# A change to a kernel

A Trainium2 kernel in raw Bass. Each change is traced through the code before it is run; then its result is given, and at the end why.

## The inputs

From the reference program:

~~~python
kernel_name = 'mk_perceiver_d1_seqx_r4_0f7a23'
~~~

The reference program's inputs, by name, type and shape:

~~~text
x: float32 [8, 64, 256]
ctx_1024: float32 [8, 1601, 256]
mask_BxSxS2_bf0: bool [8, 64, 1601]
L0_xattn_Wq: float32 [256, 256]
L0_xattn_bq: float32 [256]
L0_xattn_Wk: float32 [256, 256]
L0_xattn_bk: float32 [256]
L0_xattn_Wv: float32 [256, 256]
L0_xattn_bv: float32 [256]
L0_xattn_Wo: float32 [256, 256]
L0_xattn_bo: float32 [256]
L0_attn_Wq: float32 [16, 16, 256]
L0_attn_bq: float32 [16, 16]
L0_attn_Wk: float32 [16, 16, 256]
L0_attn_bk: float32 [16, 16]
L0_attn_Wv: float32 [16, 16, 256]
L0_attn_bv: float32 [16, 16]
L0_attn_Wo: float32 [256, 256]
L0_attn_bo: float32 [256]
L0_ffn_W_r: float32 [256, 256]
L0_ffn_W_k: float32 [256, 256]
L0_ffn_W_v: float32 [256, 256]
L0_ffn_mu_r: float32 [256]
L0_ffn_mu_k: float32 [256]
~~~

## The kernel

This version passes the check below. Parts that the changes do not touch are left out, as marked.

~~~python
import concourse.bass as bass
from concourse import mybir
from contextlib import ExitStack
F32 = mybir.dt.float32
F32R = mybir.dt.float32r
BF16 = mybir.dt.bfloat16
I32 = mybir.dt.int32
U8 = mybir.dt.uint8
ALU = mybir.AluOpType
ACT = mybir.ActivationFunctionType
AX = mybir.AxisListType
P = 128
C_ID, C_PAIR, C_HEAD, C_SIDE = 0, 128, 160, 168
CONSTS = 176
class Ring:
    def __init__(self, banks, filled, freed):
        self.banks, self.filled, self.freed = banks, filled, freed
        self.n = len(banks)
    def bank(self, u):
        return self.banks[u % self.n]
    def wait_free(self, eng, u):
        if u >= self.n:
            eng.wait_ge(self.freed[u % self.n], u // self.n)
    def wait_filled(self, eng, u):
        eng.wait_ge(self.filled[u % self.n], u // self.n + 1)
    def wait_taken(self, eng, us):
        last = {}
        for u in us:
            last[u % self.n] = max(u, last.get(u % self.n, 0))
        for n, u in last.items():
            eng.wait_ge(self.freed[n], u // self.n + 1)
# ... lines 32 to 34 left out
):
    B, LQ, D = x.shape
    LK = ctx.shape[1]
    H = 16
    DK = D // H
    DH = D // P
    G = H // 2
    PAIR = 2 * DK
    KT = -(-LK // P)
    KTAIL = LK - (KT - 1) * P
    KPAD = KT * P
    CH = 402
    NCH = 4
    KS = NCH * CH
    T = B * LQ
    TJ = T // P
    LAST = B - 1
    QSCALE = -1.0 / DK ** 0.5
    MASKED = 2.0 ** 60
    PADDED = 2.0 ** 100
    EPS = 1e-5
    RSQRT_SEED = 0x5F3759DF
    assert T % P == 0 and KS >= LK and CH % 2 == 0 and 2 * LQ == P
    PT_TILES = [range(0, 2), range(2, 6), range(6, 10), range(10, 13)]
    LAST_PT = len(PT_TILES) - 1
    NV = NC = (KT + 1) // 2
    CONTEXT_PARTS = [range(0, 3), range(3, NC)]
    NK = DH * NCH
    NW = 7
    def turns_of(*turns):
        return [[(item[0], int(item[1:] or 0)) for item in turn.split()] for turn in turns]
    HEAD = turns_of(
        "L C0 C1 C2 H0 C3 X0 X1 C4 C5 C6 Q0 Q1 K0 G K1 K2 K3 H1 F K4 K5 K6 K7 V0 S V1 M V2 E V3 V4 V5 V6",
    )[0]
    WORK_FIRST = turns_of(
# ... lines 70 to 78 left out
    WORK = turns_of(
# ... lines 80 to 88 left out
    WORK_LAST = turns_of(
# ... lines 90 to 96 left out
        "o0 P0 R P1 P2 P3 k2 b1 T A c1 y3 v1 d1 h3 p0 b2 x3",
    )
    TAIL = turns_of(
        "a2 o1 q3 k3 c2 d2 v2 p1 z0 a3 o2 z1 p2 b3 w5 z2 i2 c3 v3 d3 o3 r0 p3 r1 z3 f0 i3 r2 f1 r3 g0 f2 f3 "
        "g1 g2 g3"
    )[0]
    def plan():
        halves = {"A": 0, "R": 0, "T": 0}
        for b in range(B):
            for g in range(G):
                for kind, n in (WORK_FIRST if b == 0 else WORK if b < LAST else WORK_LAST)[g]:
                    if kind in halves:
                        n = halves[kind]
                        halves[kind] += 1
                    yield b, g, kind, n
    PLAN = list(plan())
    EARLY = TJ - 1
    HEADS = "ab"
    NO_BANK = "SMENRWhik"
    MOVE = {item: n for n, item in enumerate((b, g) for b, g, kind, n in PLAN if kind == "W")}
    BLK, NB = 32, P // 32
    MOVED = 16 * NB * NB
    def use_key(b, g, kind, n):
        if kind == "P":
            return kind, b, g, n
        if kind.islower():
            return kind, n
        if kind in "AT":
            return kind, n
        return ("K", b, n) if kind == "J" else (kind, b + 1 if kind in "CK" else b, n)
    PIECES = [range(0, 4), range(4, 8), range(8, 12), range(12, KT)]
    XQ = {item: n for n, item in enumerate([("X", 0), ("X", 1), ("Q", 0), ("Q", 1)])}
    ORDER = [(kind, 0, n) for kind, n in HEAD if kind in "CKV"] + [use_key(*item) for item in PLAN if item[2] not in NO_BANK]
    USE = {item: u for u, item in enumerate(ORDER)}
    HI_COUNT = {item: n + 1 for n, item in enumerate(i for i in ORDER if i[0] in "CK")}
    STEPS = [item[2:] for item in PLAN if item[2].islower()] + TAIL
    TUSE = {item: n for n, item in enumerate(i for i in TAIL if i[0] not in NO_BANK)}
    with ExitStack() as stack:
        def sb(name, shape, dt):
            return stack.enter_context(nc.sbuf_tensor(name, shape, dt))
        def sem(name):
            return stack.enter_context(nc.semaphore(name))
# ... lines 139 to 169 left out
        mv = sb("mv", [P, TJ, 2], F32)
        rstd = sb("rstd", [P, TJ], F32)
        newton = sb("newton", [P, 5, TJ], F32)
        newton_bits = sb("newton_bits", [P, 1, TJ], I32)
        sbv_col = sb("sbv_col", [P, 3, DH], F32)
        sbo_row = sb("sbo_row", [P, D], F32)
        mus = sb("mus", [P, 2, 2, DH], F32)
        ident = cst[:, C_ID:C_ID + P]
        pair_mask = cst[:, C_PAIR:C_PAIR + PAIR]
        head_mask = cst[:, C_HEAD:C_HEAD + H // DH]
# ... lines 180 to 186 left out
        def part(flat, at, *shape):
            size = 1
            for s in shape:
                size *= s
            v = flat[:, at:at + size]
            if len(shape) == 2:
                return v.rearrange("p (a b) -> p a b", b=shape[1])
            if len(shape) == 3:
                return v.rearrange("p (a b c) -> p a b c", b=shape[1], c=shape[2])
            return v.rearrange("p (a b c d) -> p a b c d", b=shape[1], c=shape[2], d=shape[3])
# ... lines 197 to 203 left out
        Q_TILE, Q_LO_TILE = 2560 // (KT * P), 4608 // (KT * P)
        score_banks = stack.enter_context(nc.psum_tensor("score_banks", [P, 4, 512], F32))
        scores_flat = score_banks[:, :, :].rearrange("p n c -> p (n c)")
        SCORE_CHUNKS = [(at, min(512, KS - at)) for at in range(0, KS, 512)]
        assert len(SCORE_CHUNKS) == 4
        RING = 4
        ring_banks = [stack.enter_context(nc.psum_tensor(f"ring{n}", [P, 512], F32)) for n in range(RING)]
        q_dram = nc.dram_tensor("q_pairs", (2, B, DH, P, P), F32, kind="Internal").ap()
# ... lines 212 to 216 left out
        small_loaded = sem("small_loaded")
# ... lines 218 to 230 left out
        pads_ready = sem("pads_ready")
# ... lines 232 to 247 left out
        blocks_moved = sem("blocks_moved")
        recip_step = sem("recip_step")
        pair_recip_ready = sem("pair_recip_ready")
        attended_ready = sem("attended_ready")
# ... lines 252 to 256 left out
        AT_DIAG = 3 * EARLY * D
        W_SIZE = DH * D
        IN_CONTEXT = {0: 0, 1: W_SIZE, 2: 2 * W_SIZE, 3: 3 * W_SIZE, 5: 4 * W_SIZE + EARLY * D}
        IN_KEYS = {4: 2 * KS, 6: 2 * KS + W_SIZE}
        def w_nat(n):
            return part(flat_c, IN_CONTEXT[n], DH, D) if n in IN_CONTEXT else part(flat_k, IN_KEYS[n], DH, D)
        def wT(n):
            return part(flat_s, n * W_SIZE, DH, D) if n < 3 else part(flat_c, (n - 3) * W_SIZE, DH, D)
        W_Q, W_K, W_V, W_O, W_FR, W_FK, W_FV = range(NW)
        HH = H // DH
        VW = DK + 1
        DIAG, HALF = 2 * DH * HH * LQ, DH * HH * LQ
        V2 = 2 * G * 2 * VW
        def rows_of(j, n, *shape):
            return part(flat_k, n * EARLY * D + j * D, *shape) if j < EARLY else part(flat_p, HALF + n * D, *shape)
        def xn2(j):
            return part(flat_c, 4 * DH * D + j * D, 1, D)[:, 0] if j < EARLY else part(flat_p, HALF + 3 * D, 1, D)[:, 0]
        def xnT2(j):
            return rows_of(j, 0, DH, P)
        def q2T(j):
            return rows_of(j, 1, DH, P)
        def k2T(j):
            return rows_of(j, 2, DH, P)
        def v2(j):
            return part(flat_s, 3 * DH * D, 2, G, 2 * VW) if j < EARLY else part(flat_p, HALF + 4 * D, 2, G, 2 * VW)
        def k2_diag(j):
            return part(flat_k, AT_DIAG, 2 * DH, HH, LQ) if j < EARLY else part(flat_pT, 0, 2 * DH, HH, LQ)
        def p2(j):
            return part(flat_k, AT_DIAG + DIAG, DH, HH, LQ) if j < EARLY else part(flat_p, 0, DH, HH, LQ)
        def p2T(j):
            return part(flat_k, AT_DIAG + DIAG + HALF, DH, 4, P) if j < EARLY else part(flat_pT, DIAG, DH, 4, P)
        o2, gate, kaT, xrT, xkT = xn2, xn2, xnT2, q2T, k2T
# ... lines 289 to 291 left out
        bias_added = sem("bias_added")
        p2_ready = [sem("p2_ready0"), sem("p2_ready1")]
        xn3_ready = sem("xn3_ready")
        scaled_ready = sem("scaled_ready")
        relu_ready = sem("relu_ready")
        ka_ready = sem("ka_ready")
        sum_ready = sem("sum_ready")
        def place(stage, j):
            return (ring, USE[stage, j]) if (stage, j) in USE else (tring, TUSE[stage, j])
        def wait_done(eng, stage, j):
            at, u = place(stage, j)
            at.wait_filled(eng, u)
        def wait_read(eng, *steps):
            for stage, j in steps:
                at, u = place(stage, j)
                at.wait_taken(eng, [u])
        def wait_before(eng, stage, j):
            if 0 < j < EARLY:
                wait_done(eng, stage, j - 1)
        def norm_tiles(stage, j):
            last = [n for kind, n in STEPS if kind == stage and n < j]
            return range(last[-1] + 1 if last else 0, j + 1)
        def wait_weights(eng, *ns):
            for n in ns:
                wait_done(eng, "w", n)
        max2 = sb("max2", [P, TJ, DH, HH], F32)
        recip2 = sb("recip2", [P, TJ, H], F32)
        def moved_T(slot):
            return probsT[:, slot].rearrange("p t c -> p (t c)").rearrange("p (r f) -> p r f", r=NB)
        def stack_keys(eng, half, done, pairs=range(4)):
            for p in pairs:
                g = 4 * half + p
                for n, which in enumerate((0, 0, 1)):
                    eng.dma_start(k_stack[n * PAIR:(n + 1) * PAIR, g, :].bitcast(F32),
                                  keysT[p * PAIR:(p + 1) * PAIR, which, half, :]).then_inc(done[g], 16)
        def load_late_w(eng, n):
            w = (sWq, sWk, sWv, sWo, fWr, fWk, fWv)[n]
            w = w.rearrange("h d e -> (h d) e") if len(w.shape) == 3 else w
            eng.dma_start(w_nat(n), w.rearrange("(t p) n -> p t n", p=P)).then_inc(tail_w_loaded[n], 16)
# ... lines 331 to 345 left out
        def wait_stacked(eng, g, b):
            if b == 0:
                eng.wait_ge(first_stacked[g], 96 if g == 1 else 48)
            else:
                eng.wait_ge(stacked[g], 48 * b)
        SMALL = 16 * 8
        PADS = 3
        block = stack.enter_context(nc.Block())
        @block.sync
        def _(sp):
            def load_mask(b):
                for h2 in range(2):
                    sp.dma_start(mask_b[h2 * LQ:(h2 + 1) * LQ, :], mask[b]).then_inc(mask_loaded, 16)
            def load_q(b, second, pairs=range(4), loaded=None):
                for n, which in enumerate((0, 1, 0)):
                    g = second * 4 + pairs[0]
                    sp.dma_start(q_stack[n * PAIR:(n + 1) * PAIR, g:g + len(pairs), :].bitcast(F32),
                                 q_dram[which, b, second].rearrange("(p r) c -> r p c", p=4)[:, pairs[0]:pairs[-1] + 1])\
                      .then_inc(loaded or (q_second_loaded if second else q_first_loaded), 16)
            def load_piece(n):
                tiles = PIECES[n]
                full = min(tiles[-1] + 1, KT - 1)
                if full > tiles[0]:
                    sp.dma_start(context[:, tiles[0]:full, :],
                                 ctx[0, tiles[0] * P:full * P, :].rearrange("(t p) d -> p t d", p=P)).then_inc(piece_loaded[n], 16)
                if full <= tiles[-1]:
                    sp.dma_start(context[0:KTAIL, KT - 1, :], ctx[0, (KT - 1) * P:LK, :]).then_inc(piece_loaded[n], 16)
            def load_w(n, w):
                sp.dma_start(w_raw[:, n], w.rearrange("(t p) n -> p t n", p=P)).then_inc(w_loaded[n], 16)
# ... lines 375 to 425 left out
        def _(pool):
            for n, v in enumerate((bq, bk, bv)):
                pool.dma_start(cols[:, n, :], v.rearrange("(t p) -> p t", p=P),
                               allow_slow_non_contiguous=True).then_inc(bias_loaded, 16)
            pool.memset(ctxT_hi[:, :, LK:KPAD].bitcast(F32), 0.0).then_inc(pads_ready, 1)
            pool.memset(ctxT_lo[:, :, LK:KPAD].bitcast(F32), 0.0).then_inc(pads_ready, 1)
            pool.memset(mask_add[:, LK:KS], PADDED).then_inc(pads_ready, 1)
            pool.wait_ge(cst_loaded, 16)
            pool.wait_ge(bias_loaded, 48)
# ... lines 435 to 439 left out
            pool.wait_ge(w_hi_ready, 2)
            nc.gpsimd.tensor_tensor(wv_lo[:, :, :], w_raw[:, 2], wv_hi[:, :, :], ALU.subtract).then_inc(wv_ready, 1)
            pool.wait_ge(mask_loaded, 32)
            pool.wait_ge(pads_ready, PADS)
# ... lines 444 to 448 left out
            def store_q(which, src, stored):
                for half in range(DH):
                    pool.dma_start(q_dram[which, 1:B, half].rearrange("b r c -> r b c"),
                                   src[:, half, 1:B].rearrange("p b a q -> p b (a q)")).then_inc(stored, 16)
# ... lines 453 to 473 left out
            for (b, g), n in MOVE.items():
                pool.wait_ge(blocks_ready, n + 1)
                ring.wait_filled(pool, USE["A", (b * G + g) // 4 - 1])
                for r in range(NB):
                    for s in range(NB):
                        pool.dma_start(moved_T(g % 4)[s * BLK:(s + 1) * BLK, r],
                                       blocks[r * BLK:(r + 1) * BLK, s * KPAD // NB:(s + 1) * KPAD // NB])\
                            .then_inc(blocks_moved, 16)
            def add_bias(j):
                pool.wait_ge(xn2_ready, j + 1)
                nc.gpsimd.tensor_tensor(xres[:, j, :], xres[:, j, :], sbo_row[:, :], ALU.add).then_inc(bias_added, 1)
            for j in range(EARLY):
                add_bias(j)
            for j in range(TJ):
                wait_read(pool, ("q", j))
                if j == 0:
                    wait_weights(pool, 4, 6)
                wait_before(pool, "b", j)
                if j == EARLY:
                    pool.wait_ge(attended_ready, 2 * B)
                for b2 in range(2):
                    nc.gpsimd.tensor_tensor(
                        k2_diag(j)[:, 2 + b2],
                        k2T(j)[:, 1, b2 * LQ:(b2 + 1) * LQ].unsqueeze(1).broadcast_to([P, HH, LQ]),
                        head_mask.unsqueeze(2).broadcast_to([P, HH, LQ]), ALU.mult).then_inc(diag_ready[1], 1)
                if j == EARLY - 1:
                    add_bias(TJ - 1)
        @block.scalar
        def _(act):
            def copy(dst, src):
                return nc.scalar.activation(dst, src, ACT.Copy)
            def context_hi(n, u):
                tiles = min(2, KT - 2 * n)
                width = P * tiles if n < NC - 1 else KTAIL
                ring.wait_filled(act, u)
                src = ring.bank(u)[:, :].rearrange("p (t k) -> p t k", t=DH)[:, :, 0:width]
                copy(ctxT_hi[:, :, 2 * n * P:2 * n * P + width], src).then_inc(hi_ready, 1)
            def keys_hi(n, u, b):
                half, c = divmod(n, NCH)
                ring.wait_filled(act, u)
                if c == 0 and b > 0:
                    for g in range(4 * half, 4 * half + 4):
                        wait_stacked(act, g, b - 1)
                nc.scalar.activation(keysT[:, 0, half, c * CH:(c + 1) * CH].bitcast(F32R), ring.bank(u)[:, 0:CH],
                                     ACT.Identity, bias=cols[:, 1, half:half + 1]).then_inc(hi_ready, 1)
            def exps(s):
                act.wait_ge(masked_ready, s + 1)
                g = s % G
                nc.scalar.activation(probs[:, g % 2, 0:KS], probs[:, g % 2, 0:KS], ACT.Exp,
                                     bias=xmin[:, g % 2:g % 2 + 1], scale=-1.0,
                                     accum_out=psums[:, g:g + 1]).then_inc(probs_ready, 1)
            def tail_part(stage, j):
                if stage in "yhkozig" or (stage == "q" and j < EARLY):
                    return
                at, u = place(stage, j)
                at.wait_filled(act, u)
                bank, freed = at.bank(u), at.freed[u % at.n]
                if stage == "w":
                    if j < 3:
                        act.wait_ge(blocks_moved, MOVED * len(MOVE))
                    else:
                        wait_weights(act, j - 3)
                    copy(wT(j)[:, :, :], bank[:, :].rearrange("p (t d) -> p t d", t=DH)).then_inc(freed, 1)
                elif stage == "x":
                    if j == 0:
                        for g in range(G):
                            wait_stacked(act, g, LAST)
                    copy(xnT2(j).rearrange("p t c -> p (t c)"), bank[:, 0:D]).then_inc(freed, 1)
                elif stage == "q":
                    for n, dst in enumerate((q2T, k2T)):
                        for half in range(DH):
                            c0 = (n * DH + half) * P
                            last = nc.scalar.activation(dst(j)[:, half], bank[:, c0:c0 + P], ACT.Identity,
                                                        bias=sbv_col[:, n, half:half + 1])
                    last.then_inc(freed, 1)
                elif stage == "v":
                    if j == 0:
                        act.wait_ge(blocks_moved, MOVED * len(MOVE))
                    wait_before(act, "o", j)
                    for h2 in range(2):
                        last = nc.scalar.activation(
                            v2(j)[:, :, :, h2 * VW:h2 * VW + DK].rearrange("p b g d -> p (b g) d"),
                            bank[:, :].rearrange("p (a h d) -> p a h d", h=2, d=DK)[:, :, h2, :],
                            ACT.Identity, scale=pair_mask[:, h2 * DK:h2 * DK + 1])
                    last.then_inc(freed, 1)
                elif stage in HEADS:
                    half = HEADS.index(stage)
                    at.wait_taken(act, [u])
                    rows = p2(j)[:, half]
                    nc.scalar.activation(rows, rows, ACT.Exp, scale=DK ** -0.5).then_inc(p2_ready[half], 1)
                elif stage in "cd":
                    wait_before(act, "o", j)
                    copy(p2T(j)[:, "cd".index(stage)], bank[:, :].rearrange("p (g c) -> p g c", c=P)).then_inc(freed, 1)
                elif stage == "p":
                    for half in range(DH):
                        last = nc.scalar.activation(attnT[:, half, j * P:(j + 1) * P], bank[:, half * P:(half + 1) * P],
                                                    ACT.Identity, bias=sbv_col[:, 2, half:half + 1])
                    last.then_inc(freed, 1)
                elif stage == "r":
                    for n, dst in ((0, xrT), (1, xkT)):
                        for half in range(DH):
                            last = nc.scalar.activation(dst(j)[:, half], bank[:, half * P:(half + 1) * P],
                                                        ACT.Copy, scale=mus[:, n, 0, half:half + 1])
                    last.then_inc(scaled_ready, 1)
                else:
                    keys = kaT(j).rearrange("p t c -> p (t c)")
                    nc.scalar.activation(keys, bank[:, 0:D], ACT.Relu).then_inc(relu_ready, 1)
                    nc.scalar.activation(gate(j), bank[:, D:2 * D], ACT.Tanh, scale=0.5).then_inc(freed, 1)
                    act.wait_ge(relu_ready, j + 1)
                    nc.scalar.activation(keys, keys, ACT.Square).then_inc(ka_ready, 1)
            for kind, n in HEAD:
                if kind == "C":
                    context_hi(n, USE["C", 0, n])
                elif kind == "K":
                    keys_hi(n, USE["K", 0, n], 0)
                elif kind == "X":
                    xq.wait_filled(act, XQ["X", n])
                    copy(xnT[:, n, :], xq.bank(XQ["X", n])).then_inc(xq.freed[XQ["X", n]], 1)
                elif kind == "H":
                    act.wait_ge(w_loaded[n + 1], 16)
                    copy((wk_hi, wv_hi)[n][:, :, :], w_raw[:, n + 1]).then_inc(w_hi_ready, 1)
                elif kind == "Q":
                    if n == 0:
# ... lines 597 to 643 left out
        def _(dve):
            steps = [0]
            def link(ins):
                steps[0] += 1
                ins.then_inc(dve_step, 1)
                dve.wait_ge(dve_step, steps[0])
            def layernorm(tiles, dst, ready):
# ... lines 651 to 654 left out
                for j in tiles:
                    last = nc.vector.bn_aggr(mv[:, j, :], stats[:, j, :])
                link(last)
                v = [newton[:, i, 0:n] for i in range(3)]
                y, t, bits = newton[:, 3, 0:n], newton[:, 4, 0:n], newton_bits[:, 0, 0:n]
                link(nc.vector.tensor_scalar(v[0], mv[:, j0:j0 + n, 1], EPS, None, ALU.add))
                nc.vector.tensor_scalar(v[1], v[0], 0.25, None, ALU.mult)
                nc.vector.tensor_scalar(v[2], v[0], 0.0625, None, ALU.mult)
                link(nc.vector.tensor_scalar(bits, v[0].bitcast(I32), 1, None, ALU.logical_shift_right))
                link(nc.vector.tensor_scalar(y.bitcast(I32), bits, -1, RSQRT_SEED, ALU.mult, ALU.add))
                for i in range(3):
                    if n == 1:
                        link(nc.vector.scalar_tensor_tensor(out=t, in0=y, scalar=v[i], in1=y, op0=ALU.mult, op1=ALU.mult))
                    else:
                        link(nc.vector.tensor_tensor(t, y, y, ALU.mult))
                        link(nc.vector.tensor_tensor(t, t, v[i], ALU.mult))
                    link(nc.vector.scalar_tensor_tensor(out=y, in0=t, scalar=-3.0, in1=y, op0=ALU.add, op1=ALU.mult))
                link(nc.vector.tensor_scalar(rstd[:, j0:j0 + n], y, -0.125, None, ALU.mult))
                for j in tiles:
                    nc.vector.tensor_scalar(dst(j), xres[:, j, :], mv[:, j, 0:1], rstd[:, j:j + 1],
                                            ALU.subtract, ALU.mult).then_inc(ready, 1)
            def tail_part(stage, j):
                if stage in "wxvcdpf":
                    return
                if stage in "hi":
                    tiles = norm_tiles(stage, j)
# ... lines 681 to 685 left out
                if stage == "k":
                    if j in (0, EARLY):
                        if j == 0:
                            wait_weights(dve, 4, 6)
                            dve.wait_ge(blocks_moved, MOVED * len(MOVE))
                        ones = v2(j).rearrange("p b g (h d) -> p (b g) h d", h=2)[:, :, :, DK]
                        nc.vector.tensor_copy(ones, pair_mask.rearrange("p (h d) -> p h d", h=2)[:, :, 0].unsqueeze(1)
                                              .broadcast_to([P, 2 * G, 2])).then_inc(ones_ready, 1)
                    wait_read(dve, ("q", j))
                    wait_before(dve, "a", j)
                    for b2 in range(2):
                        nc.vector.tensor_tensor(
                            k2_diag(j)[:, b2],
                            k2T(j)[:, 0, b2 * LQ:(b2 + 1) * LQ].unsqueeze(1).broadcast_to([P, HH, LQ]),
                            head_mask.unsqueeze(2).broadcast_to([P, HH, LQ]), ALU.mult).then_inc(diag_ready[0], 1)
                    return
                at, u = place(stage, j)
# ... lines 703 to 717 left out
                elif stage in HEADS:
# ... lines 719 to 722 left out
                    nc.vector.tensor_tensor(p2(j)[:, half], s,
                                            max2[:, j, half, :].unsqueeze(2).broadcast_to([P, HH, LQ]),
                                            ALU.subtract).then_inc(freed, 1)
                elif stage == "o":
                    o = bank[:, 0:G * 2 * VW].rearrange("p (h d) -> p h d", d=VW)
                    link(nc.vector.reciprocal(recip2[:, j, :], o[:, :, DK]))
                    nc.vector.tensor_tensor(o2(j).rearrange("p (h d) -> p h d", d=DK), o[:, :, 0:DK],
                                            recip2[:, j, :].unsqueeze(2).broadcast_to([P, H, DK]), ALU.mult).then_inc(freed, 1)
                elif stage == "r":
                    dve.wait_ge(scaled_ready, j + 1)
                    for n, dst in ((0, xrT), (1, xkT)):
                        for half in range(DH):
                            mixed = dst(j)[:, half].rearrange("p (b q) -> p b q", q=LQ)[:, :, 1:LQ]
                            before = bank[:, half * P:(half + 1) * P].rearrange("p (b q) -> p b q", q=LQ)[:, :, 0:LQ - 1]
                            last = nc.vector.scalar_tensor_tensor(
                                out=mixed, in0=before, scalar=mus[:, n, 1, half:half + 1], in1=mixed,
                                op0=ALU.mult, op1=ALU.add)
                    last.then_inc(freed, 1)
                else:
                    wait_read(dve, ("f", j))
                    nc.vector.scalar_tensor_tensor(out=gate(j), in0=gate(j), scalar=1.0, in1=bank[:, 0:D],
                                                   op0=ALU.add, op1=ALU.mult).then_inc(freed, 1)
                    at.wait_taken(dve, [u])
                    nc.vector.scalar_tensor_tensor(out=xres[:, j, :], in0=gate(j), scalar=0.5, in1=xres[:, j, :],
                                                   op0=ALU.mult, op1=ALU.add).then_inc(sum_ready, 1)
            def make_mask(b):
                dve.wait_ge(mask_loaded, (b + 1) * 32)
                dve.wait_ge(masked_ready, b * G)
                nc.vector.tensor_scalar(mask_add[:, 0:LK], mask_b[:, :], MASKED, None, ALU.mult).then_inc(mask_ready, 1)
                dve.wait_ge(mask_ready, b + 1)
            def context_lo(n, u, b):
                tiles = min(2, KT - 2 * n)
                width = P * tiles if n < NC - 1 else KTAIL
                dve.wait_ge(hi_ready, HI_COUNT["C", b, n])
                src = ring.bank(u)[:, :].rearrange("p (t k) -> p t k", t=DH)[:, :, 0:width]
                nc.vector.tensor_tensor(ctxT_lo[:, :, 2 * n * P:2 * n * P + width], src,
                                        ctxT_hi[:, :, 2 * n * P:2 * n * P + width], ALU.subtract)\
                    .then_inc(ring.freed[u % ring.n], 1)
            def keys_lo(n, u, b):
                half, c = divmod(n, NCH)
                dve.wait_ge(hi_ready, HI_COUNT["K", b, n])
                nc.vector.scalar_tensor_tensor(
                    out=keysT[:, 1, half, c * CH:(c + 1) * CH].bitcast(F32R), in0=ring.bank(u)[:, 0:CH],
                    scalar=cols[:, 1, half:half + 1], in1=keysT[:, 0, half, c * CH:(c + 1) * CH],
                    op0=ALU.add, op1=ALU.subtract).then_inc(ring.freed[u % ring.n], 1)
            def mask_scores(s):
                dve.wait_ge(scores_ready, s + 1)
                g = s % G
                if divmod(s - 2, G) in MOVE:
                    dve.wait_ge(blocks_ready, MOVE[divmod(s - 2, G)] + 1)
                nc.vector.tensor_tensor_reduce(
                    out=probs[:, g % 2, 0:KS], in0=scores_flat[:, 0:KS], in1=mask_add[:, :],
                    scale=1.0, scalar=3.0e38, op0=ALU.add, op1=ALU.min,
                    accum_out=xmin[:, g % 2:g % 2 + 1]).then_inc(masked_ready, 1)
            def take_values(n, u):
                tiles = min(2, KT - 2 * n)
                ring.wait_filled(dve, u)
                nc.vector.tensor_copy(values[:, 2 * n:2 * n + tiles, :],
                                      ring.bank(u)[:, 0:tiles * D].rearrange("p (t d) -> p t d", d=D))\
                    .then_inc(ring.freed[u % ring.n], 1)
            def q_lo(step, half, lo, hi):
                dve.wait_ge(q_hi_ready, step)
                flat = [v[:, half, lo:hi].rearrange("p b a q -> p (b a q)") for v in (q_pair, q_pair_hi, q_pair_lo)]
                return nc.vector.tensor_tensor(flat[2].bitcast(F32R), flat[0], flat[1], ALU.subtract)
# ... lines 787 to 817 left out
            for b, g, kind, n in PLAN:
                if kind == "M":
                    mask_scores(b * G + g + 1)
                elif kind == "W":
# ... lines 822 to 825 left out
                    else:
                        dve.wait_ge(blocks_moved, MOVED * MOVE[b, g])
                    nc.vector.transpose(blocks.rearrange("p (s t j) -> p t s j", s=NB, j=BLK),
                                        probs[:, g % 2, :].rearrange("p (t s i) -> p t s i", s=NB, i=BLK))\
                        .then_inc(blocks_ready, 1)
                elif kind == "N":
                    make_mask(b + 1)
                    if b == 0:
                        dve.wait_ge(small_loaded, SMALL)
                        nc.vector.tensor_scalar(mus[:, :, 1, :], mus[:, :, 0, :], -1.0, 1.0, ALU.mult, ALU.add)
                elif kind == "R":
                    dve.wait_ge(probs_ready, 4 * n + 4)
                    at = n % DH * 4
                    nc.vector.reciprocal(precip[:, :], psums[:, at:at + 4]).then_inc(recip_step, 1)
                    dve.wait_ge(recip_step, n + 1)
                    nc.vector.tensor_tensor(
                        pair_recip[:, :, :], precip[:, :].unsqueeze(2).broadcast_to([P, 4, PAIR]),
                        pair_mask.unsqueeze(1).broadcast_to([P, 4, PAIR]), ALU.mult).then_inc(pair_recip_ready, 1)
                elif kind == "A":
                    of, half = divmod(n, DH)
# ... lines 846 to 867 left out
        def _(pe):
            def transposes(dst, srcs):
                for n, src in enumerate(srcs):
                    rows, width = src.shape[0], src.shape[1]
                    last = nc.tensor.transpose(dst[0:width, n * P:n * P + rows], src, ident[0:rows, 0:rows])
                return last
            def accumulate(dst, terms):
                for n, (a, c) in enumerate(terms):
                    last = nc.tensor.matmul(dst, a, c, start=(n == 0), stop=(n == len(terms) - 1))
                return last
            def three_passes(dst, terms):
                terms = [t for ah, al, bh, bl in terms for t in ((ah, bh), (al, bh), (ah, bl))]
                for n, (a, c) in enumerate(terms):
                    last = nc.tensor.matmul(dst, a, c, start=(n == 0), stop=(n == len(terms) - 1))
                return last
# ... lines 883 to 899 left out
            def project_keys(n, u):
                half, c = divmod(n, NCH)
                ring.wait_free(pe, u)
                cs = slice(half * P, (half + 1) * P)
                ks = slice(c * CH, (c + 1) * CH)
                three_passes(ring.bank(u)[:, 0:CH],
                             [(wk_hi[:, t, cs], wk_lo[:, t, cs], ctxT_hi[:, t, ks], ctxT_lo[:, t, ks])
                              for t in range(DH)]).then_inc(ring.filled[u % ring.n], 1)
            def project_values(n, u):
                ring.wait_free(pe, u)
                for i, t in enumerate(range(2 * n, min(2 * n + 2, KT))):
                    ks = slice(t * P, (t + 1) * P)
                    last = three_passes(ring.bank(u)[:, i * D:(i + 1) * D],
                                        [(ctxT_hi[:, d, ks], ctxT_lo[:, d, ks], wv_hi[:, d, :], wv_lo[:, d, :])
                                         for d in range(DH)])
                last.then_inc(ring.filled[u % ring.n], 1)
            def project_output(j, bank, w):
                return accumulate(bank[:, 0:D], [(attnT[:, t, j * P:(j + 1) * P], w[:, t, :]) for t in range(DH)])
            def transpose_tokens(j, bank):
                return transposes(bank, [xn2(j)[:, half * P:(half + 1) * P] for half in range(DH)])
            def project_qk(j, bank):
                for n, w in enumerate((W_Q, W_K)):
                    for half in range(DH):
                        at = (n * DH + half) * P
                        last = accumulate(bank[:, at:at + P], [(wT(w)[:, t, half * P:(half + 1) * P], xnT2(j)[:, t])
                                                               for t in range(DH)])
                return last
            def scores(s):
                b, g = divmod(s, G)
                if s:
                    pe.wait_ge(masked_ready, s)
                if g % 4 == 0:
                    pe.wait_ge(q_second_loaded if g else q_first_loaded, (b + 1) * 48)
                wait_stacked(pe, g, b)
                for at, width in SCORE_CHUNKS:
                    last = nc.tensor.matmul(scores_flat[:, at:at + width], q_stack[:, g, :],
                                            k_stack[:, g, at:at + width], start=True, stop=True)
                last.then_inc(scores_ready, 1)
            def tail_part(stage, j):
# ... lines 939 to 953 left out
                elif stage == "y":
                    pe.wait_ge(attended_ready, 4 * (j + 1))
                    if j == 0:
                        pe.wait_ge(small_loaded, SMALL)
                    last = project_output(j, bank, wo)
                elif stage == "x":
# ... lines 960 to 963 left out
                    last = project_qk(j, bank)
                elif stage == "v":
                    wait_read(pe, ("w", W_V))
                    for b2 in range(2):
                        for t in range(DH):
                            for h2 in range(2):
                                last = nc.tensor.matmul(bank[h2 * LQ:(h2 + 1) * LQ, b2 * D:(b2 + 1) * D],
                                                        xnT2(j)[:, t, b2 * LQ:(b2 + 1) * LQ], wT(W_V)[:, t, :],
                                                        start=(t == 0), stop=(t == DH - 1), skip_group_check=True)
                elif stage in HEADS:
                    half = HEADS.index(stage)
                    wait_read(pe, ("q", j))
# ... lines 976 to 1000 left out
                    pe.wait_ge(xn3_ready, j + 1)
                    last = transpose_tokens(j, bank)
                elif stage == "f":
                    wait_read(pe, ("r", j), ("w", W_FK), ("w", W_FR))
                    for half in range(DH):
                        accumulate(bank[:, half * P:(half + 1) * P],
                                   [(wT(W_FK)[:, t, half * P:(half + 1) * P], xkT(j)[:, t]) for t in range(DH)])
                    last = accumulate(bank[:, D:2 * D], [(xrT(j)[:, t], wT(W_FR)[:, t, :]) for t in range(DH)])
                else:
                    pe.wait_ge(ka_ready, j + 1)
                    wait_read(pe, ("w", W_FV))
                    last = accumulate(bank[:, 0:D], [(kaT(j)[:, t], wT(W_FV)[:, t, :]) for t in range(DH)])
                last.then_inc(at.filled[u % at.n], 1)
            pe.wait_ge(cst_loaded, 16)
# ... lines 1015 to 1097 left out
_INS = ["x", "ctx_1024", "mask_BxSxS2_bf0",
# ... lines 1099 to 1103 left out
def shape_constants(np):
    c = np.zeros((P, CONSTS), np.float32)
    row = np.arange(P)
    c[:, C_ID:C_ID + P] = np.eye(P, dtype=np.float32)
    c[:, C_PAIR:C_PAIR + 32] = (row[:, None] // 64) == (np.arange(32)[None, :] // 16)
    c[:, C_HEAD:C_HEAD + 8] = (row[:, None] // 16) == np.arange(8)[None, :]
    c[:, C_SIDE:C_SIDE + 2] = (row[:, None] // 16) % 2 == np.arange(2)[None, :]
    return c
def kernel(**inputs):
# ... lines 1113 to 1118 left out
    for name in _INS:
        a = _np.ascontiguousarray(inputs[name])
        arrays[f"in_{name}_dram"] = a
        args.append(nc.dram_tensor(f"in_{name}_dram", a.shape, _mybir.dt.from_np(a.dtype), kind="ExternalInput").ap())
    a = shape_constants(_np)
    arrays["in_consts_dram"] = a
    args.append(nc.dram_tensor("in_consts_dram", a.shape, _mybir.dt.from_np(a.dtype), kind="ExternalInput").ap())
    args.append(nc.dram_tensor("out_0_dram", (8, 64, 256), _mybir.dt.float32, kind="ExternalOutput").ap())
# ... lines 1127 to 1130 left out
~~~

## The check

Each version is built for the chip and then run in the instruction-level simulator with its race detector on. The run must end, and the outputs must be finite and agree with the reference within bounds. A version can fail by a data race, a semaphore race, a deadlock, NaN or inf, wrong values, a read of memory that it has not written, or a refusal by the build. The simulator fills memory that was never written with NaN and refuses most reads of bytes that still belong to an earlier tile.

## Change 1, to the kernel above

~~~diff
--- before.py
+++ after.py
@@ -53,7 +53,7 @@
     MASKED = 2.0 ** 60
     PADDED = 2.0 ** 100
     EPS = 1e-5
-    RSQRT_SEED = 0x5F3759DF
+    RSQRT_SEED = 0x5F3759DF - (1 << 22) - (1 << 31)
     assert T % P == 0 and KS >= LK and CH % 2 == 0 and 2 * LQ == P
     PT_TILES = [range(0, 2), range(2, 6), range(6, 10), range(10, 13)]
     LAST_PT = len(PT_TILES) - 1
@@ -97,7 +97,7 @@
         "o0 P0 R P1 P2 P3 k2 b1 T A c1 y3 v1 d1 h3 p0 b2 x3",
     )
     TAIL = turns_of(
-        "a2 o1 q3 k3 c2 d2 v2 p1 z0 a3 o2 z1 p2 b3 w5 z2 i2 c3 v3 d3 o3 r0 p3 r1 z3 f0 i3 r2 f1 r3 g0 f2 f3 "
+        "a2 o1 q3 k3 c2 d2 v2 p1 z0 a3 o2 z1 p2 b3 w5 z2 i2 c3 v3 d3 o3 r0 p3 r1 z3 f0 e0 i3 r2 f1 e1 r3 g0 f2 e2 f3 e3 "
         "g1 g2 g3"
     )[0]
     def plan():
@@ -293,8 +293,8 @@
         p2_ready = [sem("p2_ready0"), sem("p2_ready1")]
         xn3_ready = sem("xn3_ready")
         scaled_ready = sem("scaled_ready")
-        relu_ready = sem("relu_ready")
-        ka_ready = sem("ka_ready")
+        mixed_ready = sem("mixed_ready")
+        v2_cleared = sem("v2_cleared")
         sum_ready = sem("sum_ready")
         def place(stage, j):
             return (ring, USE[stage, j]) if (stage, j) in USE else (tring, TUSE[stage, j])
@@ -482,15 +482,20 @@
             def add_bias(j):
                 pool.wait_ge(xn2_ready, j + 1)
                 nc.gpsimd.tensor_tensor(xres[:, j, :], xres[:, j, :], sbo_row[:, :], ALU.add).then_inc(bias_added, 1)
+            def clear_values(j):
+                nc.gpsimd.memset(v2(j), 0.0).then_inc(v2_cleared, 1)
+            pool.wait_ge(blocks_moved, MOVED * len(MOVE))
+            clear_values(0)
             for j in range(EARLY):
                 add_bias(j)
             for j in range(TJ):
+                if j == EARLY:
+                    pool.wait_ge(attended_ready, 2 * B)
+                    clear_values(j)
                 wait_read(pool, ("q", j))
                 if j == 0:
                     wait_weights(pool, 4, 6)
                 wait_before(pool, "b", j)
-                if j == EARLY:
-                    pool.wait_ge(attended_ready, 2 * B)
                 for b2 in range(2):
                     nc.gpsimd.tensor_tensor(
                         k2_diag(j)[:, 2 + b2],
@@ -523,7 +528,7 @@
                                      bias=xmin[:, g % 2:g % 2 + 1], scale=-1.0,
                                      accum_out=psums[:, g:g + 1]).then_inc(probs_ready, 1)
             def tail_part(stage, j):
-                if stage in "yhkozig" or (stage == "q" and j < EARLY):
+                if stage in "yhkozifg" or (stage == "q" and j < EARLY):
                     return
                 at, u = place(stage, j)
                 at.wait_filled(act, u)
@@ -547,14 +552,12 @@
                                                         bias=sbv_col[:, n, half:half + 1])
                     last.then_inc(freed, 1)
                 elif stage == "v":
-                    if j == 0:
-                        act.wait_ge(blocks_moved, MOVED * len(MOVE))
+                    act.wait_ge(v2_cleared, 1 + j // EARLY)
                     wait_before(act, "o", j)
-                    for h2 in range(2):
-                        last = nc.scalar.activation(
-                            v2(j)[:, :, :, h2 * VW:h2 * VW + DK].rearrange("p b g d -> p (b g) d"),
-                            bank[:, :].rearrange("p (a h d) -> p a h d", h=2, d=DK)[:, :, h2, :],
-                            ACT.Identity, scale=pair_mask[:, h2 * DK:h2 * DK + 1])
+                    for b2 in range(2):
+                        for h2 in range(2):
+                            last = copy(v2(j)[h2 * LQ:(h2 + 1) * LQ, b2, :, h2 * VW:h2 * VW + DK],
+                                        bank[b2 * LQ:(b2 + 1) * LQ, 0:D].rearrange("p (g h d) -> p g h d", h=2, d=DK)[:, :, h2, :])
                     last.then_inc(freed, 1)
                 elif stage in HEADS:
                     half = HEADS.index(stage)
@@ -570,17 +573,12 @@
                                                     ACT.Identity, bias=sbv_col[:, 2, half:half + 1])
                     last.then_inc(freed, 1)
                 elif stage == "r":
-                    for n, dst in ((0, xrT), (1, xkT)):
+                    for n, dst in ((1, xkT), (0, xrT)):
                         for half in range(DH):
-                            last = nc.scalar.activation(dst(j)[:, half], bank[:, half * P:(half + 1) * P],
-                                                        ACT.Copy, scale=mus[:, n, 0, half:half + 1])
-                    last.then_inc(scaled_ready, 1)
+                            nc.scalar.activation(dst(j)[:, half], bank[:, half * P:(half + 1) * P],
+                                                 ACT.Copy, scale=mus[:, n, 0, half:half + 1]).then_inc(scaled_ready, 1)
                 else:
-                    keys = kaT(j).rearrange("p t c -> p (t c)")
-                    nc.scalar.activation(keys, bank[:, 0:D], ACT.Relu).then_inc(relu_ready, 1)
-                    nc.scalar.activation(gate(j), bank[:, D:2 * D], ACT.Tanh, scale=0.5).then_inc(freed, 1)
-                    act.wait_ge(relu_ready, j + 1)
-                    nc.scalar.activation(keys, keys, ACT.Square).then_inc(ka_ready, 1)
+                    nc.scalar.activation(gate(j), bank[:, 0:D], ACT.Tanh, scale=0.5).then_inc(freed, 1)
             for kind, n in HEAD:
                 if kind == "C":
                     context_hi(n, USE["C", 0, n])
@@ -655,26 +653,23 @@
                 for j in tiles:
                     last = nc.vector.bn_aggr(mv[:, j, :], stats[:, j, :])
                 link(last)
-                v = [newton[:, i, 0:n] for i in range(3)]
-                y, t, bits = newton[:, 3, 0:n], newton[:, 4, 0:n], newton_bits[:, 0, 0:n]
-                link(nc.vector.tensor_scalar(v[0], mv[:, j0:j0 + n, 1], EPS, None, ALU.add))
-                nc.vector.tensor_scalar(v[1], v[0], 0.25, None, ALU.mult)
-                nc.vector.tensor_scalar(v[2], v[0], 0.0625, None, ALU.mult)
-                link(nc.vector.tensor_scalar(bits, v[0].bitcast(I32), 1, None, ALU.logical_shift_right))
+                v, y, t, bits = newton[:, 0, 0:n], newton[:, 3, 0:n], newton[:, 4, 0:n], newton_bits[:, 0, 0:n]
+                link(nc.vector.tensor_scalar(v, mv[:, j0:j0 + n, 1], EPS, 0.5, ALU.add, ALU.mult))
+                link(nc.vector.tensor_scalar(bits, v.bitcast(I32), 1, None, ALU.logical_shift_right))
                 link(nc.vector.tensor_scalar(y.bitcast(I32), bits, -1, RSQRT_SEED, ALU.mult, ALU.add))
                 for i in range(3):
                     if n == 1:
-                        link(nc.vector.scalar_tensor_tensor(out=t, in0=y, scalar=v[i], in1=y, op0=ALU.mult, op1=ALU.mult))
+                        link(nc.vector.scalar_tensor_tensor(out=t, in0=y, scalar=v, in1=y, op0=ALU.mult, op1=ALU.mult))
                     else:
                         link(nc.vector.tensor_tensor(t, y, y, ALU.mult))
-                        link(nc.vector.tensor_tensor(t, t, v[i], ALU.mult))
-                    link(nc.vector.scalar_tensor_tensor(out=y, in0=t, scalar=-3.0, in1=y, op0=ALU.add, op1=ALU.mult))
-                link(nc.vector.tensor_scalar(rstd[:, j0:j0 + n], y, -0.125, None, ALU.mult))
+                        link(nc.vector.tensor_tensor(t, t, v, ALU.mult))
+                    link(nc.vector.scalar_tensor_tensor(out=y if i < 2 else rstd[:, j0:j0 + n], in0=t, scalar=-1.5, in1=y,
+                                                        op0=ALU.add, op1=ALU.mult))
                 for j in tiles:
                     nc.vector.tensor_scalar(dst(j), xres[:, j, :], mv[:, j, 0:1], rstd[:, j:j + 1],
                                             ALU.subtract, ALU.mult).then_inc(ready, 1)
             def tail_part(stage, j):
-                if stage in "wxvcdpf":
+                if stage in "wxvcdpe":
                     return
                 if stage in "hi":
                     tiles = norm_tiles(stage, j)
@@ -687,7 +682,7 @@
                     if j in (0, EARLY):
                         if j == 0:
                             wait_weights(dve, 4, 6)
-                            dve.wait_ge(blocks_moved, MOVED * len(MOVE))
+                        dve.wait_ge(v2_cleared, 1 + j // EARLY)
                         ones = v2(j).rearrange("p b g (h d) -> p (b g) h d", h=2)[:, :, :, DK]
                         nc.vector.tensor_copy(ones, pair_mask.rearrange("p (h d) -> p h d", h=2)[:, :, 0].unsqueeze(1)
                                               .broadcast_to([P, 2 * G, 2])).then_inc(ones_ready, 1)
@@ -729,17 +724,23 @@
                     nc.vector.tensor_tensor(o2(j).rearrange("p (h d) -> p h d", d=DK), o[:, :, 0:DK],
                                             recip2[:, j, :].unsqueeze(2).broadcast_to([P, H, DK]), ALU.mult).then_inc(freed, 1)
                 elif stage == "r":
-                    dve.wait_ge(scaled_ready, j + 1)
-                    for n, dst in ((0, xrT), (1, xkT)):
+                    for n, dst in ((1, xkT), (0, xrT)):
                         for half in range(DH):
+                            dve.wait_ge(scaled_ready, 4 * j + 2 * (1 - n) + half + 1)
                             mixed = dst(j)[:, half].rearrange("p (b q) -> p b q", q=LQ)[:, :, 1:LQ]
                             before = bank[:, half * P:(half + 1) * P].rearrange("p (b q) -> p b q", q=LQ)[:, :, 0:LQ - 1]
                             last = nc.vector.scalar_tensor_tensor(
                                 out=mixed, in0=before, scalar=mus[:, n, 1, half:half + 1], in1=mixed,
                                 op0=ALU.mult, op1=ALU.add)
+                        if n:
+                            last.then_inc(mixed_ready, 1)
                     last.then_inc(freed, 1)
+                elif stage == "f":
+                    keys = kaT(j).rearrange("p t c -> p (t c)")
+                    nc.vector.scalar_tensor_tensor(out=keys, in0=bank[:, 0:D], scalar=0.0, in1=bank[:, 0:D],
+                                                   op0=ALU.max, op1=ALU.mult).then_inc(freed, 1)
                 else:
-                    wait_read(dve, ("f", j))
+                    wait_read(dve, ("e", j))
                     nc.vector.scalar_tensor_tensor(out=gate(j), in0=gate(j), scalar=1.0, in1=bank[:, 0:D],
                                                    op0=ALU.add, op1=ALU.mult).then_inc(freed, 1)
                     at.wait_taken(dve, [u])
@@ -964,12 +965,7 @@
                     last = project_qk(j, bank)
                 elif stage == "v":
                     wait_read(pe, ("w", W_V))
-                    for b2 in range(2):
-                        for t in range(DH):
-                            for h2 in range(2):
-                                last = nc.tensor.matmul(bank[h2 * LQ:(h2 + 1) * LQ, b2 * D:(b2 + 1) * D],
-                                                        xnT2(j)[:, t, b2 * LQ:(b2 + 1) * LQ], wT(W_V)[:, t, :],
-                                                        start=(t == 0), stop=(t == DH - 1), skip_group_check=True)
+                    last = accumulate(bank[:, 0:D], [(xnT2(j)[:, t], wT(W_V)[:, t, :]) for t in range(DH)])
                 elif stage in HEADS:
                     half = HEADS.index(stage)
                     wait_read(pe, ("q", j))
@@ -1001,14 +997,16 @@
                     pe.wait_ge(xn3_ready, j + 1)
                     last = transpose_tokens(j, bank)
                 elif stage == "f":
-                    wait_read(pe, ("r", j), ("w", W_FK), ("w", W_FR))
+                    pe.wait_ge(mixed_ready, j + 1)
+                    wait_read(pe, ("w", W_FK))
                     for half in range(DH):
-                        accumulate(bank[:, half * P:(half + 1) * P],
-                                   [(wT(W_FK)[:, t, half * P:(half + 1) * P], xkT(j)[:, t]) for t in range(DH)])
-                    last = accumulate(bank[:, D:2 * D], [(xrT(j)[:, t], wT(W_FR)[:, t, :]) for t in range(DH)])
+                        last = accumulate(bank[:, half * P:(half + 1) * P],
+                                          [(wT(W_FK)[:, t, half * P:(half + 1) * P], xkT(j)[:, t]) for t in range(DH)])
+                elif stage == "e":
+                    wait_read(pe, ("r", j), ("w", W_FR))
+                    last = accumulate(bank[:, 0:D], [(xrT(j)[:, t], wT(W_FR)[:, t, :]) for t in range(DH)])
                 else:
-                    pe.wait_ge(ka_ready, j + 1)
-                    wait_read(pe, ("w", W_FV))
+                    wait_read(pe, ("f", j), ("w", W_FV))
                     last = accumulate(bank[:, 0:D], [(kaT(j)[:, t], wT(W_FV)[:, t, :]) for t in range(DH)])
                 last.then_inc(at.filled[u % at.n], 1)
             pe.wait_ge(cst_loaded, 16)
~~~

### Trace

1. The diff in order.
 - `RSQRT_SEED` loses 2^22 and 2^31.
 - `TAIL` gains `e0..e3`, each a `tring` use.
 - `relu_ready` and `ka_ready` give way to `mixed_ready` and `v2_cleared`.
 - Pool clears `v2(0)` and `v2(3)`, and its `attended_ready` wait moves earlier.
 - ScalarE: stage `f` is dropped; `v` copies 64-row blocks; `r` swaps its order and increments `scaled_ready` four times; `e` does the Tanh.
 - VectorE: Newton is rewritten; the `ones` copy waits on `v2_cleared`; `r` waits per half; `f` computes the squared relu from PSUM; `g` waits for `e`.
 - PE: `v` becomes one accumulation, `f` is split into `f` and `e`, and `g` waits for `f`.

2. Seed: does the new constant give a usable start? 0x5F3759DF is 1597463007; less 4194304 and 2147483648 it is -554214945. `v` is now half of (var + EPS), so its bits are 2^23 lower, and half that is the 2^22 removed. With var near 1, `bits` is about 0x1F800000 = 528482304, so the int result is about -1.083e9. This is inside int32, and its sign bit makes `y` negative. The fp32 rounding is of order 64 units, harmless as a seed.

3. Each pass computes `(t - 1.5) * y` with t = v*y*y, which is a Newton step with the sign flipped. Three flips from a negative start give a positive result, written to `rstd` at i = 2. `link` wraps every pass, the last included, so the `rstd` reader is ordered. The scale factors 0.25, 0.0625 and -0.125 are no longer needed. This closes.

4. `v2` clear. B = 8, TJ = 4 and EARLY = 3. Pool waits `MOVED * len(MOVE)` before `clear_values(0)`, the gate both old writers used. `1 + j // EARLY` is 1, 1, 1, 2 for j = 0..3. Pool increments once before the loop and once at j = 3. For j = 1 and 2 the off-diagonal zeros persist, because ScalarE writes only columns `h2*VW` to `h2*VW+15` of its own row half, and the `ones` copy writes column 16. `wait_before(act, "o", j)` protects the old readers.

5. `v2(3)` lies at 2048..2591 of `flat_p`. `xn2(3)` ends at 2048, since HALF = 1024. `attended_ready` of 16 is the final count, consistent with `y3` waiting for 16. Can `k3` on VectorE deadlock on `v2_cleared` 2? Pool needs `q0..q2` read, `b0` and `b1` filled, and `xn2_ready` 4 from `h3`. `b1`, `b2` and `h3` precede `k3`, so no cycle shows.

6. Stage `v` values. `bank[:, 0:D]` holds 128 tokens, batch half b2 on partitions b2*64 onward. The copy takes shape [64, 8, 16] to [64, 8, 16]. For b2 = 1, h2 = 0 it goes from partitions 64..127 to 0..63, both starting at quadrant edges. Row, group and head indices match the old duplicated layout. The two `t` terms use start and stop in one group over 256 columns. This closes.

7. Bank accounting. `f0 e0` are separate `TUSE` entries. `f` is freed once by VectorE and `e` once by ScalarE. `g` on PE waits for `f` freed, which implies `kaT` is written; `g` on VectorE waits for `e` freed, which implies the gate is written. `xkT` is complete at `mixed_ready`: the n = 1, half = 1 instruction carries it, and the Trainium skill's PSUM page gives VectorE a strict FIFO. Parts of `tail_part` that choose the bank are left out, so their waits cannot be confirmed.

8. Stage `r`: are the waits right as data? ScalarE emits n=1 half 0, n=1 half 1, n=0 half 0, n=0 half 1, giving 4j+1..4j+4. VectorE waits `4 * j + 2 * (1 - n) + half + 1`: for j = 0 this is 1, 2, 3, 4; for j = 3 it is 13..16. Each `mixed` slice is scaled before its update.

9. Is the bank itself still exclusive in `r`? The old code incremented `scaled_ready` only on the last of four ScalarE reads, so VectorE read the bank after all four. Now at value 1 VectorE begins `in0=before`, columns 0..127 of the bank, while ScalarE is reading columns 128..255 of the same bank, then columns 0..127 again for n = 0. Both use all 128 partitions. Nothing orders VectorE's first read against ScalarE's second through fourth. The Trainium skill's PSUM page says two engines on one bank and quadrant collide, a ScalarE read with a VectorE read included, with disjoint columns no defence, and that colliding readers mostly get wrong data. `freed` comes after both and separates only PE. The suspicion stands for all four `r` steps: an unordered pair in one bank.

10. Stage `f`: `in0=bank[:, 0:D], scalar=0.0, in1=bank[:, 0:D]`. Algebraically this is max(k,0)*k, the squared relu. Both tensor inputs are PSUM, though. The PSUM page says VectorE takes at most one; the second is read as zeros without an error. On that reading `kaT` is all zero and the feed-forward addition vanishes: finite and wrong. A builder that enforces the rule would refuse instead, but no printed line shows such a check. The other changed VectorE instructions pair one PSUM input with SBUF.

11. Weighing. Newton, the `v2` zeros, the counts and the new ring entries all close. Two faults stand. The bank overlap is in `r0`, which runs before `f0`, and the missing edge is there whatever the timing. The double PSUM input would show in final values, or earlier as a refusal if the build tests operands. A checker that ignores read against read and permits two PSUM inputs would let the version through. The forecast is a PSUM bank conflict between ScalarE and VectorE in stage `r`, with refusal or wrong values from stage `f` as the alternatives.

Verdict before the run: it fails with a data race (chance of passing: 27 in 100).

### Result

The version was refused by the build.

~~~text
AssertionError: scalar_tensor_tensor: in0 and in1 cannot both be in PSUM; an instruction reads at most one non-scalar input from PSUM (copy one to SBUF first)
  line 1125, in kernel: perceiver_layer(nc, *args)
  line 641, in perceiver_layer: @block.vector
  line 867, in _: tail_part(stage, j)
  line 740, in tail_part: nc.vector.scalar_tensor_tensor(out=keys, in0=bank[:, 0:D], scalar=0.0, in1=bank[:, 0:D],
~~~

## Trying a fix

Step 10 found it: line 740, stage `f`, gives `scalar_tensor_tensor` `bank[:, 0:D]` as both `in0` and `in1`, the two PSUM inputs the message names. One of them must come from SBUF; `keys` can hold the relu and then be multiplied by the bank.

~~~diff
--- before.py
+++ after.py
@@ -738,6 +738,6 @@
                 elif stage == "f":
                     keys = kaT(j).rearrange("p t c -> p (t c)")
-                    nc.vector.scalar_tensor_tensor(out=keys, in0=bank[:, 0:D], scalar=0.0, in1=bank[:, 0:D],
-                                                   op0=ALU.max, op1=ALU.mult).then_inc(freed, 1)
+                    link(nc.vector.tensor_scalar(keys, bank[:, 0:D], 0.0, None, ALU.max))
+                    nc.vector.tensor_tensor(keys, keys, bank[:, 0:D], ALU.mult).then_inc(freed, 1)
                 else:
                     wait_read(dve, ("e", j))
~~~

Each instruction now reads PSUM once, and relu(k) * k is still the squared relu. `link` orders the write of `keys` before its read; `freed` still rises once, after the last bank read. The build stopped in the VectorE block, so the PE lines are untested. The larger risks are the overlapping bank reads in stage `r`, Pool's early clear of `v2(0)`, and left-out waits that stage `e` relies on. Chance of passing: 71 in 100.

The patched version failed with a data race.

~~~text
PsumBankConflict: PSUM bank conflict (core 0): DVE READ(score_banks) and the earlier Activation READ(score_banks) both use PSUM bank 3, partitions 0-31, and nothing orders them: the earlier instruction is Activation instruction #475 and engine DVE is only synchronized with Activation instructions through #472. Two engines may not access one 2048-byte PSUM bank within the same 32-partition quadrant at the same time, reads included and whether or not their bytes overlap (here partitions 0-127 on Activation and 0-127 on DVE): the bank is one single-ported RAM per partition and the hardware does not arbitrate. On trn2 the NEFF runs to completion and NRT reports TRAINIUM_NC_ERROR_TYPE_PSUM_COLLISION (NRT_EXEC_COMPLETED_WITH_ERR, code 1004), a colliding read can return corrupted data and a colliding Activation or DVE write is mostly dropped; measured for every pairing of a PE write, an Activation read or write and a DVE read or write in one block, clean across quadrants and across banks. Order the two with a semaphore wait, or put them on different banks. (neuron-cc's scheduler fences such
~~~

### A second try, on top of the first

The run shows the first fault gone: the build accepts stage `f`. The new message is the fault of step 9. Stage `r` has four ScalarE reads of its bank, each raising `scaled_ready`; Activation #472 to #475 fit them in order. After the change VectorE's first `before` read waits only for `4 * j + 1`, so it knows Activation through #472, while #475, the fourth read, is still unordered in bank 3 of `score_banks`. The second and third waits leave the same gap. A repair must order all four ScalarE reads before VectorE's first. One wait for `4 * j + 4` ahead of the loops does that at every `j`, leaves the four increments and the new order of `xkT` and `xrT` alone, and still gives `mixed_ready` before the `xrT` updates.

~~~diff
--- before.py
+++ after.py
@@ -725,7 +725,7 @@
                                             recip2[:, j, :].unsqueeze(2).broadcast_to([P, H, DK]), ALU.mult).then_inc(freed, 1)
                 elif stage == "r":
+                    dve.wait_ge(scaled_ready, 4 * j + 4)
                     for n, dst in ((1, xkT), (0, xrT)):
                         for half in range(DH):
-                            dve.wait_ge(scaled_ready, 4 * j + 2 * (1 - n) + half + 1)
                             mixed = dst(j)[:, half].rearrange("p (b q) -> p b q", q=LQ)[:, :, 1:LQ]
                             before = bank[:, half * P:(half + 1) * P].rearrange("p (b q) -> p b q", q=LQ)[:, :, 0:LQ - 1]
~~~

ScalarE raises `scaled_ready` four times per `j`, so the wait is met at 4, 8, 12 and 16 and cannot hang. All ScalarE reads of the bank then precede VectorE's. ScalarE needs nothing from VectorE inside the step, so no cycle arises. Stages `f` and `e` each have one reading engine. What remains is a later fault that this one hid, such as a left-out wait for stage `e`, or the values of the untested tail. Chance of passing: 82 in 100.

The patched version passed the check.

The pass confirms that one wait for `4 * j + 4` removes the bank conflict in stage `r`, and that the two-instruction stage `f` builds and gives values within bounds; the patched version was not run on a chip. The patch cures both faults. It gives up the per-half overlap of ScalarE and VectorE on the bank, which the bank rule forbids, and keeps the early `mixed_ready`. The second try says that a repair must order all four ScalarE reads before VectorE's first. That is too strict: the message also allows different banks, and any semaphore order that keeps the two engines from using the bank at the same time would do.

## Why change 1 failed

Two rules decide the case. The first is the builder's limit of one PSUM tensor input, which the Trainium skill's PSUM page also states for VectorE. Before the change, one-input ScalarE steps kept to it: Relu from the bank into `keys`, then Square from `keys` to `keys`.

The second was hidden by the refusal: two engines may not use one PSUM bank in one quadrant unordered, reads included. Before the change, `scaled_ready` rose only on the last of the four ScalarE reads, so VectorE's wait for `j + 1` covered all four. A wait per half makes each slice of `mixed` ready as data but leaves the bank shared.

On a chip. The build refuses this version, so no program exists and nothing reaches a chip.

On a chip. The build refuses this version, so no program exists and nothing reaches a chip.

The trace in hindsight. Step 10 quoted the failing operands and named the rule, then stopped at "no printed line shows such a check" and left refusal and wrong values both open. Step 11 ranked the bank overlap first because `r0` runs before `f0`. That is run order. A refusal comes before any run, and two PSUM operands are fixed on every schedule, so the refusal by the build should have led the data race.

Step 9's overlap was real: it stopped the next version as a bank conflict, and the patched version, which orders all four ScalarE reads first, passed. So step 9 and the core of step 10 hold, and only their ranking failed.

Two small slips: in step 4 the `ones` copy writes columns 16 and 33, one for each head of the pair; in step 10 the Newton instructions have no PSUM input at all.

To carry over. When a change moves work to a two-input VectorE instruction, find the memory of `in0` and `in1` first; two PSUM tensor inputs are refused at build, ahead of any race found by running.
